# A change to a kernel

A Trainium2 kernel in raw Bass. Each change is traced through the code before it is run; then its result is given, and at the end why.

## The inputs

The reference program's inputs, by name, type and shape:

~~~text
x: float32 [4, 512, 512]
itok_BxS_13_99985: int32 [4, 512]
ctx_2048: float32 [4, 512, 512]
mask_Bx1xS2_ff0: float32 [4, 1, 512]
L0_attn_Wl: float32 [512, 640]
L0_attn_bl: float32 [640]
L0_attn_Wr: float32 [512, 640]
L0_attn_br: float32 [640]
L0_attn_conv_w: float32 [4, 1, 640]
L0_attn_conv_b: float32 [640]
L0_attn_Wa: float32 [640, 640]
L0_attn_ba: float32 [640]
L0_attn_Wi: float32 [640, 640]
L0_attn_bi: float32 [640]
L0_attn_lam: float32 [640]
L0_attn_Wo: float32 [640, 512]
L0_attn_bo: float32 [512]
L0_ffn_router_w: float32 [64, 512]
L0_ffn_router_bias: float32 [64]
L0_ffn_gate_w: float32 [64, 128, 512]
L0_ffn_up_w: float32 [64, 128, 512]
L0_ffn_down_w: float32 [64, 512, 128]
L0_ffn_sh_gate_w: float32 [2, 512, 512]
L0_ffn_sh_up_w: float32 [2, 512, 512]
L0_ffn_sh_down_w: float32 [2, 512, 512]
L1_attn_Wq: float32 [512, 512]
L1_attn_Wk: float32 [512, 512]
L1_attn_Wv: float32 [512, 512]
L1_attn_Wo: float32 [512, 512]
L1_ffn_ln1_w: float32 [512]
L1_ffn_ln2_w: float32 [512]
L1_ffn_kv_d_w: float32 [512, 128]
L1_ffn_q_d_w: float32 [512, 128]
L1_ffn_k_u_w: float32 [128, 256]
L1_ffn_v_u_w: float32 [128, 512]
L1_ffn_q_u_w: float32 [128, 256]
L1_ffn_rope_k_w: float32 [512, 256]
L1_ffn_rope_q_w: float32 [128, 256]
L1_ffn_o_w: float32 [512, 512]
L1_ffn_sh_gate: float32 [512, 256]
L1_ffn_sh_up: float32 [512, 256]
L1_ffn_sh_down: float32 [256, 512]
L1_ffn_r_gate: float32 [7, 512, 256]
L1_ffn_r_up: float32 [7, 512, 256]
L1_ffn_r_down: float32 [7, 256, 512]
L1_ffn_router_w: float32 [512, 7]
L1_ffn_router_b: float32 [7]
~~~

## The kernel

This version passes the check below. Parts that the changes do not touch are left out, as marked.

~~~python
from contextlib import ExitStack, contextmanager
import numpy as np
import concourse.bass as bass
from concourse import mybir
P = 128
B, S, D = 4, 512, 512
TOKENS = B * S
TILES = TOKENS // P
KD = D // P
HID = 640
KH = HID // P
EPS = 1e-5
# ... lines 13 to 23 left out
        self.engine, self.semaphore, self.n = engine, semaphore, 0
# ... lines 25 to 36 left out
    for now, following in zip(numbers, numbers[1:] + [None]):
# ... lines 38 to 57 left out
W_BYTES = 4 * 4 * KD * D
WEIGHT_ROOM = (W_BYTES + 3 * 4 * KH * HID) // 4
def next_place(nc):
    return -(-nc.sbuf_base // 32) * 32
def rglru_layer(nc, d, x1, route, place, expert_sums, ident):
    with stage_of(nc) as ctx:
        def sb(name, shape, dt=F32):
            return ctx.enter_context(nc.sbuf_tensor("A_" + name, shape, dt))
        def sb_at(offset, name, shape, dt=F32):
            return nc.alloc_sbuf_tensor_at("A_" + name, shape, dt, offset=offset).ap()
        def sb_twice(name, shape, other, other_shape, dt=F32, other_dt=F32):
            offset = next_place(nc)
            return sb(name, shape, dt), sb_at(offset, other, other_shape, other_dt)
        def sem(name):
            return stage_semaphore(nc, ctx, "A_" + name)
# ... lines 73 to 81 left out
        xT, x_lo = sb_twice("xT", [P, KD, S], "x_lo", [P, KD, S], other_dt=F32R)
        xrow_last, x_hi = sb_twice("xrow_last", [P, KD, D], "x_hi", [P, KD, S], other_dt=F32R)
# ... lines 84 to 94 left out
        w_b, w_b_hi, w_b_lo, who, row, tile_expert = route
        ps = ctx.enter_context(nc.psum_tensor("A_ps", [P, 8, 512], F32))
        E, T = EXPERTS_B, TILES
        tok, tokf, myself = sb("tok", [P, T], I32), sb("tokf", [P, T]), sb("myself", [P, T], I32)
        before, ones, count_up = sb("before", [P, P]), sb("ones", [P, P]), sb("count_up", [P, TILES_B + 1])
# ... lines 100 to 109 left out
        vec_in, x_in, xr_in, xr_last_in, out_done = (sem(n) for n in ("vec_in", "x_in", "xr_in", "xr_last_in", "out_done"))
# ... lines 111 to 118 left out
        x_hi_ready, x_lo_ready, u_hi_ready, u_lo_ready = (sem(n) for n in ("x_hi_ready", "x_lo_ready", "u_hi_ready", "u_lo_ready"))
# ... lines 120 to 231 left out
        def _(act):
# ... lines 233 to 236 left out
            def high_x(b):
                act.wait_ge(x_in, b * 16)
                nc.scalar.copy(x_hi, xT[:]).then_inc(x_hi_ready, 1)
# ... lines 240 to 321 left out
        def _(pe):
            def product(out, w_hi, w_lo, m, x_hi, x_lo, chunks, first_of=None):
                now = slice(m * P, (m + 1) * P)
# ... lines 325 to 369 left out
            def gates(b):
# ... lines 371 to 373 left out
                middle = 0 < b < B - 1
# ... lines 375 to 432 left out
        def _(dve):
# ... lines 434 to 466 left out
            def low_x(b):
                dve.wait_ge(x_hi_ready, b)
                nc.vector.tensor_tensor(flat(x_lo), flat(xT[:]), flat(x_hi).bitcast(F32), ALU.subtract).then_inc(x_lo_ready, 1)
# ... lines 470 to 622 left out
EXPERTS_B = 4
# ... lines 624 to 626 left out
def tokenid_expert_layer(nc, d, x1, x2, c_scale, c_quant, route, ident):
    with stage_of(nc) as ctx:
        def sb(name, shape, dt=F32):
            return ctx.enter_context(nc.sbuf_tensor("B_" + name, shape, dt))
        def sem(name):
            return stage_semaphore(nc, ctx, "B_" + name)
        def sems(name):
            return [sem(f"{name}{j}") for j in range(AHEAD)]
        E, AHEAD = EXPERTS_B, 5
        _, w_hi, w_lo, who, row, tile_expert = route
# ... lines 637 to 639 left out
        xg = [sb(f"xg{j}", [P, D]) for j in range(AHEAD)]
        res, y = ([sb(f"{n}{j}", [P, D]) for j in range(AHEAD)] for n in ("res", "y"))
        x_hi, x_lo, h_hi, h_lo = ([sb(f"{n}{j}", [P, KD, P], F32R) for j in (0, 1)] for n in ("x_hi", "x_lo", "h_hi", "h_lo"))
# ... lines 643 to 645 left out
        ps = ctx.enter_context(nc.psum_tensor("B_ps", [P, 8, 512], F32))
# ... lines 647 to 703 left out
        def _(act):
# ... lines 705 to 710 left out
            def high_x(n):
                act.wait_ge(x_turned, n + 1)
                if n >= 2:
                    act.wait_ge(product1, n - 1)
                nc.scalar.copy(x_hi[n % 2][:], ps[:, n % 2, :].rearrange("p (k m) -> p k m", k=KD)).then_inc(x_hi_ready, 1)
# ... lines 716 to 730 left out
            for n in range(TILES_B + 1):
# ... lines 732 to 739 left out
                b, part = part_of_c(n + 1)
# ... lines 741 to 802 left out
        def _(dve):
            steps = Steps(dve, dve_step)
            def low_x(n):
                dve.wait_ge(x_hi_ready, n + 1)
                if n >= 2:
                    dve.wait_ge(product1, n - 1)
                nc.vector.tensor_tensor(x_lo[n % 2][:], ps[:, n % 2, :].rearrange("p (k m) -> p k m", k=KD), x_hi[n % 2][:].bitcast(F32),
                                        ALU.subtract).then_inc(x_lo_ready, 1)
            def low_h(n):
# ... lines 812 to 814 left out
                nc.vector.tensor_tensor(h_lo[n % 2][:], ps[:, 4 + n % 2, :].rearrange("p (k m) -> p k m", k=KD), h_hi[n % 2][:].bitcast(F32),
                                        ALU.subtract).then_inc(h_lo_ready, 1)
# ... lines 817 to 843 left out
            def quantise_c(b, part):
                now = c[:, b]
# ... lines 846 to 851 left out
                else:
                    if b:
                        dve.wait_ge(c_stored, 16 * b)
                    nc.vector.tensor_tensor(cq[:], now, big[:], ALU.subtract).then_inc(c_ready, 1)
                    dve.wait_ge(c_ready, b + 1)
            low_x(0)
            for n in range(TILES_B):
# ... lines 859 to 862 left out
                b, part = part_of_c(n)
# ... lines 864 to 874 left out
E_C, K_C, F_C, CAP = 64, 4, 128, 64
PAIRS = E_C // 2
SHARED, F_SHARED = 2, 512
# ... lines 878 to 886 stand in the diff
    STEPS = UNITS * 2 * KF
    LATE = STEPS - LATE_UNITS * 2 * KF
    LOADS = [range(i, min(i + 3, TILES)) for i in range(0, TILES, 3)]
    def step_of(n):
        unit, i = divmod(n, 2 * KF)
# ... lines 892 to 903 stand in the diff
            return [sem(f"{name}{j}") for j in range(n)]
# ... lines 905 to 924 stand in the diff
        share, place, kept, slotf, drop = (sb(n, [P, K_C, GROUP]) for n in ("share", "place", "kept", "slotf", "drop"))
        sloti, pairi, half = (sb(n, [P, K_C, GROUP], I32) for n in ("sloti", "pairi", "half"))
        twice = sb("twice", [P, TILES], I32)
        address = sb("address", [P, B, K_C, GROUP], I32)
        power, stats, mv, rstd, shift = sb("power", [P, GROUP]), sb("stats", [P, 6]), sb("mv", [P, TILES, 2]), sb("rstd", [P, TILES]), sb("shift", [P, TILES])
        before32, ones32 = picked[:, 0].rearrange("p t e -> p (t e)")[:, 0:P], picked[:, 1].rearrange("p t e -> p (t e)")[:, 0:P]
# ... lines 931 to 938 stand in the diff
                             "placed", "address_ready"))
        scattered, gathered, stored = sem("scattered"), sems("gathered"), sems("stored")
        xg_turned, xgT_ready, gated, th_ready, hid_ready, hid_turned, hidT_ready, y_in_psum, y_ready = (
            sem(n) for n in ("xg_turned", "xgT_ready", "gated", "th_ready", "hid_ready", "hid_turned", "hidT_ready",
                             "y_in_psum", "y_ready"))
        gate_s, up_s, th_s_ready, gu_ready, hs_ready, down_s, added = (
            sem(n) for n in ("gate_s", "up_s", "th_s_ready", "gu_ready", "hs_ready", "down_s", "added"))
        sums_in, summed, var_ready, rstd_ready, shift_ready, normal = (
            sems("sums_in", RING), sem("summed"), sem("var_ready"), sem("rstd_ready"), sem("shift_ready"), sem("normal"))
# ... lines 948 to 950 left out
        def _(sp):
            sp.dma_start(acc[:, 0:4, :], x2[0:S, :].rearrange("(t p) n -> p t n", p=P)).then_inc(x_in[0], 16)
            for n, t in (("moe_router", router), ("moe_bias", bias), ("myself", myself)):
                sp.dma_start(t[:], d[n]).then_inc(consts_in, 16)
# ... lines 955 to 975 stand in the diff
            for j, tiles in enumerate(LOADS):
                if j >= RING:
                    sp.wait_ge(summed, LOADS[j - RING][-1] + 1)
                n = len(tiles)
                sp.dma_start(ring[j % RING][:].rearrange("p e n -> p (e n)")[:, 0:2 * n * D].rearrange("p (t n) -> p t n", t=n),
                             sums.rearrange("(t p h) d -> p t (h d)", p=P, h=2)[:, tiles[0]:tiles[0] + n, :]
                             ).then_inc(sums_in[j % RING], 16)
        @block.gpsimd
        def _(pool):
# ... lines 985 to 988 left out
            pool.wait_ge(cleared, 16)
            pool.wait_ge(consts_in, 16 * 6)
# ... lines 991 to 998 left out
            pool.wait_ge(slots_in, 16)
# ... lines 1000 to 1027 left out
        def _(act):
            def keep_xT(b):
                for k in range(KD):
                    act.wait_ge(x_turned, b * KD + k + 1)
                    nc.scalar.copy(xT[:, k, b * S:(b + 1) * S], ps[:, 4 + k % 2, :]).then_inc(xT_ready, 1)
            def exponentials(b):
                act.wait_ge(max_ready, b + 1)
                for t in range(GROUP):
# ... lines 1036 to 1042 stand in the diff
                    act.wait_ge(gate_s, m + 1)
                    if m >= 2:
# ... lines 1045 to 1050 stand in the diff
                    act.wait_ge(gated, q - 1)
                nc.scalar.copy(xgT[q % 2][:], ps[:, 4, :].rearrange("p (k m) -> p k m", k=KD)).then_inc(xgT_ready, 1)
            def gate(q):
                act.wait_ge(gated, q + 1)
# ... lines 1055 to 1057 left out
            def result(q):
                act.wait_ge(y_in_psum, q + 1)
                if q >= 2:
                    act.wait_ge(stored[q % 2], 16 * (q // 2))
                else:
                    act.wait_ge(slots_in, 16)
                nc.scalar.activation(y[q % 2][:], ps[:, 7, :], ACT.Copy, scale=of_slot[:, q, 2:3].bitcast(F32)).then_inc(y_ready, 1)
            def normalise(t):
                act.wait_ge(shift_ready, t + 1)
# ... lines 1067 to 1079 stand in the diff
                    exponentials(3)
            for q in range(-2, PAIRS + 1):
# ... lines 1082 to 1095 stand in the diff
                normalise(t)
        @block.tensor
        def _(pe):
            def turn_batch(b):
                pe.wait_ge(x_in[b], 16)
                for k in range(KD):
                    if b * KD + k >= 2:
                        pe.wait_ge(xT_ready, b * KD + k - 1)
# ... lines 1104 to 1107 left out
            def logits(b):
                pe.wait_ge(xT_ready, (b + 1) * KD)
                if b >= 2:
                    pe.wait_ge(placed, b - 1)
                for t in range(GROUP):
                    for k in range(KD):
                        last = nc.tensor.matmul(ps[:, 6 + b % 2, t * E_C:(t + 1) * E_C],
                                                xT[:, k, (b * GROUP + t) * P:(b * GROUP + t + 1) * P],
                                                router[:, k, :], start=(k == 0), stop=(k == KD - 1))
                last.then_inc(logits_ready, 1)
            def places(b):
                pe.wait_ge(mask_ready, b + 1)
                pe.wait_ge(exp_ready, b + 1)
                nc.tensor.matmul(ps[:, 6 + b % 2, 0:W], before[:], mask16[:].rearrange("p t e -> p (t e)"), start=True, stop=False)
                nc.tensor.matmul(ps[:, 6 + b % 2, 0:W], ones[:], earlier[:].rearrange("p t e -> p (t e)"), start=False,
# ... lines 1123 to 1154 stand in the diff
                if q == 0:
                    pe.wait_ge(hs_ready, EARLY_STEPS // (2 * KF) * KF + min(EARLY_STEPS % (2 * KF), KF))
                else:
                    pe.wait_ge(xgT_ready, q)
                for k in range(KD):
                    last = nc.tensor.transpose(ps[:, 4, k * P:(k + 1) * P], xg[q % 2][:, k * P:(k + 1) * P], ident[:])
                last.then_inc(xg_turned, 1)
            def gates(q):
                pe.wait_ge(xgT_ready, q + 1)
                pe.wait_ge(ring_in[q % RING], 16 * (q // RING + 1))
# ... lines 1165 to 1171 left out
                last.then_inc(gated, 1)
            def turn_hidden(q):
                pe.wait_ge(hid_ready, q + 1)
                if q >= 1:
                    pe.wait_ge(hidT_ready, q)
                else:
                    pe.wait_ge(placed, B)
# ... lines 1179 to 1184 stand in the diff
                    last = nc.tensor.matmul(ps[e * CAP:(e + 1) * CAP, 7, :], hidT[q % 2][:, e * CAP:(e + 1) * CAP],
                                            ring[q % RING][:, e, KD * 2 * F_C:], start=True, stop=True)
                last.then_inc(y_in_psum, 1)
            turn_batch(0)
            pe.wait_ge(consts_in, 16 * 6)
# ... lines 1190 to 1208 left out
            for q in range(-2, PAIRS + 1):
# ... lines 1210 to 1215 left out
                if 0 <= q < PAIRS:
# ... lines 1217 to 1219 left out
            pe.wait_ge(xgT_ready, PAIRS)
            pe.wait_ge(hid_ready, PAIRS)
            for n in range(LATE, STEPS):
                shared_step(n)
# ... lines 1224 to 1230 stand in the diff
                steps.after(nc.vector.tensor_tensor(biased[:], scores, bias[:].unsqueeze(1).to_broadcast([P, GROUP, E_C]), ALU.add))
                if b >= 1:
                    dve.wait_ge(exp_ready, b)
                nc.vector.tensor_reduce(neg_max[:], scores, AX_X, ALU.max, negate=True).then_inc(max_ready, 1)
                for t in range(GROUP):
                    last = nc.vector.max(best[:, t, :], biased[:, t, :])
# ... lines 1237 to 1256 left out
            def share_out(b):
# ... lines 1258 to 1279 left out
                nc.vector.tensor_tensor(entry[:, tiles, :, 1].rearrange("p t k -> p k t"), half[:],
                                        twice[:, tiles].unsqueeze(1).to_broadcast([P, K_C, GROUP]), ALU.bitwise_or)
                nc.vector.scalar_tensor_tensor(out=entry[:, tiles, :, 2].bitcast(F32).rearrange("p t k -> p k t"), in0=share[:],
                                               scalar=0.5, in1=total[:].unsqueeze(1).to_broadcast([P, K_C, GROUP]),
                                               op0=ALU.mult, op1=ALU.mult)
                steps.after(nc.vector.tensor_scalar(sloti[:], sloti[:], P - 1, None, ALU.bitwise_and))
# ... lines 1286 to 1296 stand in the diff
                    dve.wait_ge(gu_ready, m + 1)
                    dve.wait_ge(up_s, m + 1)
                    if i == 0 and unit:
# ... lines 1300 to 1312 stand in the diff
                    dve.wait_ge(hid_turned, q - 1)
                steps.after(nc.vector.scalar_tensor_tensor(out=hid[q % 2][:], in0=th[q % 2][:], scalar=1.0, in1=ps[:, 5, 0:F_C],
                                                           op0=ALU.add, op1=ALU.mult))
                nc.vector.tensor_tensor(hid[q % 2][:], hid[q % 2][:], ps[:, 5, F_C:2 * F_C], ALU.mult).then_inc(hid_ready, 1)
            def keep_hidden(q):
                dve.wait_ge(hid_turned, q + 1)
                if q >= 2:
                    dve.wait_ge(y_in_psum, q - 1)
                nc.vector.tensor_copy(hidT[q % 2][:], ps[:, 6, 0:P]).then_inc(hidT_ready, 1)
            def sum_rows(t):
                if t % 3 == 0:
                    dve.wait_ge(sums_in[t // 3 % RING], 16 * (t // 3 // RING + 1))
                steps.after(nc.vector.tensor_tensor(acc[:, t, :], acc[:, t, :], sums_of(t, 0), ALU.add))
                nc.vector.tensor_tensor(acc[:, t, :], acc[:, t, :], sums_of(t, 1), ALU.add).then_inc(summed, 1)
# ... lines 1327 to 1331 left out
            def shifts(part, first, n):
                dve.wait_ge(rstd_ready, part + 1)
                nc.vector.scalar_tensor_tensor(out=shift[:, first:first + n], in0=mv[:, first:first + n, 0], scalar=-1.0,
                                               in1=rstd[:, first:first + n], op0=ALU.mult, op1=ALU.mult).then_inc(shift_ready, n)
            dve.wait_ge(consts_in, 16 * 6)
            nc.vector.memset(so_far[:], 0.0)
            nc.vector.tensor_scalar(twice[:], myself[:], 2, None, ALU.mult)
            nc.vector.tensor_copy(entry[:, :, :, 0], myself[:].unsqueeze(2).to_broadcast([P, TILES, K_C]))
            nc.vector.tensor_copy(before[:], before32)
            nc.vector.tensor_copy(ones[:], ones32).then_inc(converted, 1)
# ... lines 1342 to 1356 stand in the diff
            share_out(2)
            shared_step(6)
            shared_step(7)
            pick(3)
            shared_step(8)
            choose(3)
            shared_step(9)
# ... lines 1364 to 1400 left out
def window_attention_layer(nc, d, rows, amax_row, ident):
    FIRST, LAST, SLOTS = -3, CHUNKS + 1, 8
# ... lines 1403 to 1422 left out
    for i in range(FIRST, LAST + 1):
# ... lines 1424 to 1426 left out
        for at in range(2 * SLOTS):
            many = max(len(pieces), 2 * SLOTS)
            now = [piece for piece in pieces[at * many // (2 * SLOTS):(at + 1) * many // (2 * SLOTS)] if piece]
# ... lines 1430 to 1433 left out
    with stage_of(nc) as ctx:
        def sb(name, shape, dt=F32):
            return ctx.enter_context(nc.sbuf_tensor("D_" + name, shape, dt))
        def sem(name):
            return stage_semaphore(nc, ctx, "D_" + name)
        mask = sb("mask", [P, 256])
        wq, wk, wv, wo = (sb(n, [P, KD, D]) for n in ("wq", "wk", "wv", "wo"))
        x = [rows[:, 4 * b:4 * b + 4, :] for b in range(B)]
        xT = sb("xT", [P, KD, S])
# ... lines 1443 to 1454 left out
        ps = ctx.enter_context(nc.psum_tensor("D_ps", [P, 8, 512], F32))
# ... lines 1456 to 1459 left out
        x_turned, xT_ready, qk_ready, hi_ready, rest_ready, mid_ready, lo_ready = (
# ... lines 1461 to 1509 left out
        def _(pool):
# ... lines 1511 to 1520 left out
            def cut(n, s):
                kb, at = s % 4, n * SLOTS + s
                for pair in (0, 1):
                    now = probs[at % 2][:, 2 * pair:2 * pair + 2, :]
# ... lines 1525 to 1540 left out
        def _(act):
# ... lines 1542 to 1551 left out
            def middle(m):
# ... lines 1553 to 1565 left out
            def exponentials(n, s):
                kb, at = s % 4, n * SLOTS + s
                w = 256 if kb < 3 else 128
                for pair in (0, 1):
                    unit = 2 * at + pair
# ... lines 1571 to 1605 left out
        def _(pe):
            def fill(kind, n, k):
                j = number[kind, n]
                bank = j % 2
# ... lines 1610 to 1643 left out
            def scores_for_max(n, u):
                t, c, unit = u // 4, n % 4, n * 16 + u
# ... lines 1646 to 1661 left out
            def scores_for_exp(n, s):
# ... lines 1663 to 1667 left out
                for pair in (0, 1):
                    unit = 2 * (n * SLOTS + s) + pair
                    if unit >= 3:
                        pe.wait_ge(exp_ready, unit - 2)
                    bank = ps[:, 4 + unit % 3, :]
# ... lines 1673 to 1722 left out
        def _(dve):
# ... lines 1724 to 1732 left out
            def maximum(n, u):
                t = u // 4
                first = 0 if t else 128
                unit = n * 16 + u
# ... lines 1737 to 1741 left out
                for h in (0, 1):
                    head = u % 4 * 2 + h
                    now = ps[:, 2 + u % 2, h * 256 + first:(h + 1) * 256]
# ... lines 1745 to 1769 left out
            def add(n):
                b, t = divmod(n, 4)
                dve.wait_ge(out_ready, n + 1)
                row = x[b][:, t, :]
# ... lines 1774 to 1778 left out
            def normalise(n):
                b, t = divmod(n, 4)
                dve.wait_ge(rstd_ready, n + 1)
                row = x[b][:, t, :]
# ... lines 1783 to 1817 left out
def fp8_layer(nc, d, x, amax_row, c_scale, c_quant, ident, late, first_normed, load_constants):
    with stage_of(nc) as ctx:
        def sb(name, shape, dt=F32):
            return ctx.enter_context(nc.sbuf_tensor("E_" + name, shape, dt))
        def sem(name):
            return stage_semaphore(nc, ctx, "E_" + name)
        ident16 = sb("ident16", [P, P], BF16)
        minus_mean, variance, rstd = late
        mask = sb("mask", [P, B, D])
# ... lines 1827 to 1834 left out
        ps = ctx.enter_context(nc.psum_tensor("E_ps", [P, 4, 512], F32))
# ... lines 1836 to 2009 left out
N_EXPERTS, F_LAT, TOP_K = 8, 256, 2
# ... lines 2011 to 2014 left out
GROUP = 4
def latent_layer(nc, d, acc, amax_row, c_scale, c_quant, ident, out):
    with stage_of(nc) as ctx:
        def sb(name, shape, dt=F32):
            return ctx.enter_context(nc.sbuf_tensor("G_" + name, shape, dt))
# ... lines 2020 to 2030 left out
        shared_gate, shared_up = (spare[:, j * KD * F_LAT:(j + 1) * KD * F_LAT].rearrange("p (k f) -> p k f", k=KD) for j in (0, 1))
# ... lines 2032 to 2037 left out
            def sem(name):
                return stage_semaphore(nc, constants, "F_" + name)
# ... lines 2040 to 2071 left out
def latent_attention(nc, d, weights, arrivals, late, ctx, acc, hT, at_all, ident, ln2, spare, shared, places, choices, table, sums, normed):
    CHUNKS = B * GROUP
    FIRST, LAST, SLOTS = -3, CHUNKS, 6
# ... lines 2075 to 2112 left out
        return KD if kind in ("low", "out", "logits", "gate", "up") or (kind == "rope" and n % 2) else 1
# ... lines 2114 to 2116 left out
    for i in range(FIRST, LAST + 1):
# ... lines 2118 to 2120 left out
        for at in range(2 * SLOTS):
            room += ROOM[at % 4] / (sum(ROOM) * SLOTS / 2)
            now = []
# ... lines 2124 to 2148 left out
    def sb(name, shape, dt=F32):
        return ctx.enter_context(nc.sbuf_tensor("F_" + name, shape, dt))
    def sem(name):
        return stage_semaphore(nc, ctx, "F_" + name)
# ... lines 2153 to 2157 left out
    mask, ones = sb("mask", [P, P], BF16), sb("ones", [P, P], BF16)
# ... lines 2159 to 2161 left out
    xT = spare[:, 4 * D:4 * D + KD * S].rearrange("p (k q) -> p k q", k=KD)
# ... lines 2163 to 2175 left out
    R = E - 1
# ... lines 2177 to 2181 left out
    carry, chosen = (mask32[:, j * 64:j * 64 + 8 * R].rearrange("p (e j) -> p e j", e=R) for j in (0, 1))
# ... lines 2183 to 2186 left out
    shared_gate, shared_up, shared_down = shared
    total = sb("total", [P, 4, 1])
    ps = ctx.enter_context(nc.psum_tensor("F_ps", [P, 8, 512], F32))
    stored, m_stacked = sem("stored"), sem("m_stacked")
    shared_in = sem("shared_in")
# ... lines 2192 to 2196 left out
    mean_ready, rms_ready, xn_ready, x_turned, xT_ready, low_in_psum, low_ready = (sem(n) for n in (
        "mean_ready", "rms_ready", "xn_ready", "x_turned", "xT_ready", "low_in_psum", "low_ready"))
    raw_in_psum, raw_ready, plain_ready, turned_in_psum, turned_taken, full_ready, nope_in_psum, nope_ready, feature_ready = (
        sem(n) for n in ("raw_in_psum", "raw_ready", "plain_ready", "turned_in_psum", "turned_taken", "full_ready", "nope_in_psum",
                         "nope_ready", "feature_ready"))
# ... lines 2202 to 2476 left out
                last = nc.tensor.matmul(bank, (shared_gate if kind == "gate" else shared_up)[:, k, m * P:(m + 1) * P],
                                        hT[:, u, k, :], start=(k == 0), stop=(k == KD - 1))
# ... lines 2479 to 2633 left out
            nc.vector.scalar_tensor_tensor(out=th[n % MF][:], in0=th[n % MF][:], scalar=1.0, in1=bank_of("gate", n),
                                           op0=ALU.add, op1=ALU.mult).then_inc(gu_ready, 1)
# ... lines 2636 to 2639 left out
            nc.vector.tensor_tensor(hid[u][:, m, :], th[m][:], bank_of("up", n), ALU.mult).then_inc(hid_ready, 1)
# ... lines 2641 to 2745 left out
def latent_experts(nc, d, ctx, acc, hT, high_place, ident, ln2, shared, places, choices, table, sums, normed, out):
    def sb(name, shape, dt=F32):
        return ctx.enter_context(nc.sbuf_tensor("G_" + name, shape, dt))
    def sem(name):
        return stage_semaphore(nc, ctx, "G_" + name)
    E = N_EXPERTS
    R, T = E - 1, TOP_K * TILES
    shared_gate, shared_up, shared_down = shared
# ... lines 2754 to 2758 left out
    ps = ctx.enter_context(nc.psum_tensor("G_ps", [P, 8, 512], F32))
# ... lines 2760 to 2763 left out
    place = next_place(nc)
# ... lines 2765 to 2777 left out
        place = next_place(nc)
        hid = [sb(f"hid{j}", [P, MF, S]) for j in (0, 1)]
        x_hi = [nc.alloc_sbuf_tensor_at(f"G_x_hi{j}", [P, KD, P], F32R, offset=place + j * 4 * KD * P).ap() for j in (0, 1)]
        scattered, gathered_who, row_ready, w_ready, whoT_ready, who_turned, who_ready = (sem(n) for n in (
            "scattered", "gathered_who", "row_ready", "w_ready", "whoT_ready", "who_turned", "who_ready"))
        gated, th_ready, hid_ready, down_ready, added = (sem(n) for n in ("gated", "th_ready", "hid_ready", "down_ready", "added"))
        down_in_place, high_ready = sem("down_in_place"), sem("high_ready")
        dve_step = sem("dve_step2")
        xg, y = ([sb(f"{n}{j}", [P, D]) for j in (0, 1)] for n in ("xg", "y"))
        place = next_place(nc)
        xgT = [sb(f"xgT{j}", [P, KD, P]) for j in (0, 1)]
        x_lo = [nc.alloc_sbuf_tensor_at(f"G_x_lo{j}", [P, KD, P], F32R, offset=place + j * 4 * KD * P).ap() for j in (0, 1)]
        place = next_place(nc)
# ... lines 2791 to 2794 left out
        x_hi_ready, x_lo_ready = ([sem(f"{n}{j}") for j in (0, 1)] for n in ("x_hi_ready", "x_lo_ready"))
        (gathered, x_turned, xT_ready, product1, tile_th_ready, tile_hid_ready, hid_turned, hidT_ready, product2, y_ready, stored) = (
            [sem(f"{n}{j}") for j in (0, 1)] for n in ("gathered", "x_turned", "xT_done", "product1_", "tile_th_ready",
                                                       "tile_hid_ready", "hid_turned", "hidT_ready", "product2_",
                                                       "tile_y", "stored"))
# ... lines 2800 to 2897 left out
            def high_x(i, c):
                a = c % 2
                act.wait_ge(xT_ready[a], done(i, c))
                nc.scalar.copy(x_hi[a], xgT[a][:]).then_inc(x_hi_ready[a], 1)
# ... lines 2902 to 3082 left out
            def low_x(i, c):
                a = c % 2
                dve.wait_ge(x_hi_ready[a], done(i, c))
                nc.vector.tensor_tensor(x_lo[a], xgT[a][:], x_hi[a].bitcast(F32), ALU.subtract).then_inc(x_lo_ready[a], 1)
# ... lines 3087 to 3140 left out
def program(nc, d, out):
# ... lines 3142 to 3146 left out
    with ExitStack() as held:
        place = next_place(nc)
        whole = held.enter_context(nc.sbuf_tensor("weights", [P, WEIGHT_ROOM], F32))
        w = nc.alloc_sbuf_tensor_at("B_w", [P, EXPERTS_B, KD, D], F32, offset=place).ap()
        w_lo = nc.alloc_sbuf_tensor_at("B_w_lo", [P, EXPERTS_B, KD, D], F32R, offset=place).ap()
        w_hi = nc.alloc_sbuf_tensor_at("B_w_hi", [P, EXPERTS_B, KD, D], F32R, offset=place + W_BYTES).ap()
        route = [w, w_hi, w_lo] + [held.enter_context(nc.sbuf_tensor("B_" + n, shape, I32)) for n, shape in (
# ... lines 3154 to 3178 left out
    gate, up = (f(n).transpose(0, 2, 1).reshape(PAIRS, 2, KD, P, F_C).transpose(0, 3, 1, 2, 4) for n in ("gate_w", "up_w"))
# ... lines 3180 to 3237 left out
~~~

## The check

Each version is built for the chip and then run in the instruction-level simulator with its race detector on. The run must end, and the outputs must be finite and agree with the reference within bounds. A version can fail by a data race, a semaphore race, a deadlock, NaN or inf, wrong values, a read of memory that it has not written, or a refusal by the build. The simulator fills memory that was never written with NaN and refuses most reads of bytes that still belong to an earlier tile. The race detector takes semaphore waits and drains, with what follows from them, as order. Queue order serves between TensorE's matmuls and transposes, except in the row-tile case below; on another engine it does not order a compute instruction's write after an earlier compute instruction's read, whatever the distance. It also counts as data races, when nothing orders them, two engines on one PSUM bank and 32-partition quadrant, reads included; two matmuls from different row tiles of one tiling mode into one bank and quadrant; and two Pool instructions in which different Q7 cores both read or both write the same 16 partitions, the cores being counted from each operand's start partition. A wait on an engine's compute instruction covers its earlier compute instructions. Most reads of SBUF or PSUM bytes last written under another tensor's name are refused, padding included.

## Change 1, to the kernel above

~~~diff
--- before.py
+++ after.py
@@ -878,9 +878,9 @@
 KF = F_SHARED // P
 DROPPED = 1 << 16
 UNITS = B * SHARED
-EARLY_STEPS = 20
+EARLY_STEPS = 24
 LATE_UNITS = 2
-RING = 4
+RING = 3
 def moe_layer(nc, d, x2, acc, sums, ident):
     GROUP = 4
     W = GROUP * E_C
@@ -892,12 +892,18 @@
         return unit, i // KF, i % KF
     def side_by_side(n):
         return n < EARLY_STEPS or n >= LATE
+    def pair_at(n):
+        return (n - EARLY_STEPS) * PAIRS // (LATE - EARLY_STEPS)
     middle = {}
     for n in range(EARLY_STEPS, LATE):
-        middle.setdefault((n - EARLY_STEPS) * PAIRS // (LATE - EARLY_STEPS), []).append(n)
+        middle.setdefault(pair_at(n), []).append(n)
+    HALF = B * KF
+    LAST_GATE, LAST_DOWN = (B - 1) * 2 * KF + KF - 1, B * 2 * KF - 1
     with stage_of(nc) as ctx:
         def sb(name, shape, dt=F32):
             return ctx.enter_context(nc.sbuf_tensor("C_" + name, shape, dt))
+        def sb_at(place, name, shape, dt):
+            return nc.alloc_sbuf_tensor_at("C_" + name, shape, dt, offset=place).ap()
         def sem(name):
             return stage_semaphore(nc, ctx, "C_" + name)
         def sems(name, n=2):
@@ -905,20 +911,36 @@
         slots = nc.dram_tensor("slots", (E_C * CAP, 3), I32).ap()
         ps = ctx.enter_context(nc.psum_tensor("C_ps", [P, 8, 512], F32))
         xT = sb("xT", [P, KD, TOKENS])
-        w_shared = [sb(n, [P, KD, SHARED * F_SHARED]) for n in ("gate_shared", "up_shared")]
-        down_shared = sb("down_shared", [P, SHARED * KF, D])
+        place = next_place(nc)
+        w_shared = [sb(n, [P, KD, F_SHARED]) for n in ("gate_shared", "up_shared")]
+        w_lo = [sb_at(place + i * 4 * KD * F_SHARED, n, [P, KD, F_SHARED], F32R) for i, n in enumerate(("gate_lo", "up_lo"))]
+        w_hi = [sb(n, [P, KD, F_SHARED], F32R) for n in ("gate_hi", "up_hi")]
+        place = next_place(nc)
+        down_shared, down_lo = sb("down_shared", [P, KF, D]), sb_at(place, "down_lo", [P, KF, D], F32R)
+        down_hi = sb("down_hi", [P, KF, D], F32R)
+        x_hi, x_lo = sb("x_hi", [P, KD, S], F32R), sb("x_lo", [P, KD, S], F32R)
         ring = [sb(f"ring{r}", [P, 2, 3 * 512]) for r in range(RING)]
-        th_s, gu_s, hs = [sb(f"th_s{j}", [P, 512]) for j in (0, 1)], sb("gu_s", [P, 512]), sb("hs", [P, KF, 512])
-        xg, xgT, y = [sb(f"xg{j}", [P, D]) for j in (0, 1)], [sb(f"xgT{j}", [P, KD, P]) for j in (0, 1)], [sb(f"y{j}", [P, D]) for j in (0, 1)]
+        th_s, gu_s = [sb(f"th_s{j}", [P, 512]) for j in (0, 1)], sb("gu_s", [P, 512])
+        place = next_place(nc)
+        hs, hs_lo = sb("hs", [P, KF, 512]), sb_at(place, "hs_lo", [P, KF, 512], F32R)
+        hs_hi = sb("hs_hi", [P, KF, 512], F32R)
+        place_xg = next_place(nc)
+        xg, xgT = [sb(f"xg{j}", [P, D]) for j in (0, 1)], [sb(f"xgT{j}", [P, KD, P]) for j in (0, 1)]
+        place_y = next_place(nc)
+        y = [sb(f"y{j}", [P, D]) for j in (0, 1)]
+        place_th = next_place(nc)
         th, hid, hidT = ([sb(f"{n}{j}", [P, P]) for j in (0, 1)] for n in ("th", "hid", "hidT"))
+        per_choice = [P, K_C, GROUP, E_C]
+        chosen, picked = (sb_at(place_xg + i * 4 * K_C * W, n, per_choice, F32) for i, n in enumerate(("chosen", "picked")))
+        biased = sb_at(place_y, "biased", [P, GROUP, E_C], F32)
+        expd = [sb_at(place_y + 4 * W, "expd0", [P, GROUP, E_C], F32), sb_at(place_th, "expd1", [P, GROUP, E_C], F32)]
+        mask = sb_at(place_th + 4 * W, "mask", [P, GROUP, E_C], F32)
         before, ones = sb("before", [P, P], BF16), sb("ones", [P, P], BF16)
         router, count_up, bias = sb("router", [P, KD, E_C]), sb("count_up", [P, E_C]), sb("bias", [P, E_C])
         myself, of_slot = sb("myself", [P, TILES], I32), sb("of_slot", [P, PAIRS, 3], I32)
         empty = y[1][:, 0:PAIRS * 3].bitcast(I32).rearrange("p (n o) -> p n o", o=3)
         entry = sb("entry", [P, TILES, K_C, 3], I32)
-        biased, expd = sb("biased", [P, GROUP, E_C]), [sb(f"expd{j}", [P, GROUP, E_C]) for j in (0, 1)]
-        chosen, picked = (sb(n, [P, K_C, GROUP, E_C]) for n in ("chosen", "picked"))
-        mask, so_far = sb("mask", [P, GROUP, E_C]), sb("so_far", [P, E_C])
+        so_far = sb("so_far", [P, E_C])
         mask16, earlier = sb("mask16", [P, GROUP, E_C], BF16), sb("earlier", [P, GROUP, E_C], BF16)
         neg_max, total = sb("neg_max", [P, GROUP]), sb("total", [P, GROUP])
         best, best_at, at = sb("best", [P, GROUP, 8]), sb("best_at", [P, GROUP, 8], U32), sb("at", [P, K_C, GROUP])
@@ -931,8 +953,11 @@
         def sums_of(tile, half):
             i = tile % 3 * 2 + half
             return ring[tile // 3 % RING][:].rearrange("p e n -> p (e n)")[:, i * D:(i + 1) * D]
-        consts_in, shared_in, down_in, cleared, slots_in = (sem(n) for n in ("consts_in", "shared_in", "down_in", "cleared", "slots_in"))
-        x_in, ring_in = sems("x_in", B), sems("ring_in", RING)
+        consts_in, down_in, cleared, slots_in = (sem(n) for n in ("consts_in", "down_in", "cleared", "slots_in"))
+        shared_in, w_hi_ready, w_lo_ready = sems("shared_in"), sems("w_hi_ready"), sems("w_lo_ready")
+        down_hi_ready, down_lo_ready, x_hi_ready, x_lo_ready, hs_hi_ready, hs_lo_ready = (sem(n) for n in (
+            "down_hi_ready", "down_lo_ready", "x_hi_ready", "x_lo_ready", "hs_hi_ready", "hs_lo_ready"))
+        x_in, ring_in, ring_down_in = sems("x_in", B), sems("ring_in", RING), sems("ring_down_in", RING)
         empty_ready, converted = sem("empty_ready"), sem("converted")
         x_turned, xT_ready, logits_ready, max_ready, exp_ready, mask_ready, place_ready, placed, address_ready = (
             sem(n) for n in ("x_turned", "xT_ready", "logits_ready", "max_ready", "exp_ready", "mask_ready", "place_ready",
@@ -955,21 +980,46 @@
             sp.dma_start(before32, d["before"]).then_inc(consts_in, 16)
             sp.dma_start(ones32, d["ones"]).then_inc(consts_in, 16)
             sp.dma_start(count_up[:], d["count_up"][:, 0:E_C]).then_inc(consts_in, 16)
+            def load_gates(part, half):
+                sp.dma_start(w_shared[part][:], d["moe_sh_" + ("gate", "up")[part]].rearrange("(k p) f -> p k f", p=P)
+                             [:, :, half * F_SHARED:(half + 1) * F_SHARED]).then_inc(shared_in[part], 16)
+            def load_down(half):
+                sp.dma_start(down_shared[:], d["moe_sh_down"].rearrange("(k p) n -> p k n", p=P)[:, half * KF:(half + 1) * KF, :]
+                             ).then_inc(down_in, 16)
+            def load_pair_gates(q):
+                sp.dma_start(ring[q % RING][:, :, 0:2 * KD * F_C], d["moe_experts"][q][:, :, 0:2 * KD * F_C]
+                             ).then_inc(ring_in[q % RING], 16)
+            def load_pair_down(q):
+                sp.dma_start(ring[q % RING][:, :, 2 * KD * F_C:], d["moe_experts"][q][:, :, 2 * KD * F_C:]
+                             ).then_inc(ring_down_in[q % RING], 16)
+            load_gates(0, 0)
             for b in range(1, B):
                 sp.dma_start(acc[:, b * 4:b * 4 + 4, :], x2[b * S:(b + 1) * S, :].rearrange("(t p) n -> p t n", p=P)
                              ).then_inc(x_in[b], 16)
+                if b == 1:
+                    load_gates(1, 0)
             sp.wait_ge(empty_ready, 1)
             sp.dma_start(slots.rearrange("(p n) o -> p (n o)", p=P), empty.rearrange("p n o -> p (n o)")).then_inc(cleared, 16)
-            for w, n in zip(w_shared, ("gate", "up")):
-                sp.dma_start(w[:], d["moe_sh_" + n].rearrange("(k p) f -> p k f", p=P)).then_inc(shared_in, 16)
-            sp.dma_start(down_shared[:], d["moe_sh_down"].rearrange("(k p) n -> p k n", p=P)).then_inc(down_in, 16)
+            load_down(0)
             for q in range(RING):
-                sp.dma_start(ring[q][:], d["moe_experts"][q]).then_inc(ring_in[q], 16)
+                load_pair_gates(q)
+                load_pair_down(q)
             sp.wait_ge(scattered, 16 * K_C * TILES)
             sp.dma_start(of_slot[:].rearrange("p n o -> p (n o)"), slots.rearrange("(p n) o -> p (n o)", p=P)).then_inc(slots_in, 16)
-            for q in range(RING, PAIRS):
-                sp.wait_ge(y_in_psum, q - RING + 1)
-                sp.dma_start(ring[q % RING][:], d["moe_experts"][q]).then_inc(ring_in[q % RING], 16)
+            for q in range(RING, PAIRS + 2):
+                if q == pair_at(LAST_GATE) + 1 + RING:
+                    sp.wait_ge(up_s, HALF)
+                    load_gates(0, 1)
+                    load_gates(1, 1)
+                if q == pair_at(LAST_DOWN) + 1 + RING:
+                    sp.wait_ge(down_s, HALF)
+                    load_down(1)
+                if q < PAIRS:
+                    sp.wait_ge(gated, q - RING + 1)
+                    load_pair_gates(q)
+                if RING <= q - 2:
+                    sp.wait_ge(y_in_psum, q - 2 - RING + 1)
+                    load_pair_down(q - 2)
             sp.wait_ge(y_in_psum, PAIRS)
             for j in (0, 1):
                 sp.wait_ge(stored[j], 16 * (PAIRS // 2))
@@ -1036,7 +1086,19 @@
                     last = nc.scalar.activation(expd[b % 2][:, t, :], ps[:, 6 + b % 2, t * E_C:(t + 1) * E_C], ACT.Exp,
                                                 bias=neg_max[:, t:t + 1])
                 last.then_inc(exp_ready, 1)
-            def shared_gate(n):
+            def high_of_gates(part, half):
+                act.wait_ge(shared_in[part], 16 * (half + 1))
+                nc.scalar.copy(w_hi[part][:], w_shared[part][:]).then_inc(w_hi_ready[part], 1)
+            def high_of_down(half):
+                act.wait_ge(down_in, 16 * (half + 1))
+                nc.scalar.copy(down_hi[:], down_shared[:]).then_inc(down_hi_ready, 1)
+            def high_x(unit):
+                b = unit % B
+                act.wait_ge(xT_ready, (b + 1) * KD)
+                if unit:
+                    act.wait_ge(up_s, unit * KF)
+                nc.scalar.copy(x_hi[:], xT[:, :, b * S:(b + 1) * S]).then_inc(x_hi_ready, 1)
+            def shared_step(n):
                 unit, down, i = step_of(n)
                 if not down:
                     m = unit * KF + i
@@ -1045,6 +1107,16 @@
                         act.wait_ge(gu_ready, m - 1)
                     bank = 4 * (m % 2) if side_by_side(n) else 0
                     nc.scalar.activation(th_s[m % 2][:], ps[:, bank, :], ACT.Tanh, scale=0.5).then_inc(th_s_ready, 1)
+                    act.wait_ge(hs_ready, m + 1)
+                    nc.scalar.copy(hs_hi[:, i, :], hs[:, i, :]).then_inc(hs_hi_ready, 1)
+                elif i == 0 and unit + 1 < UNITS:
+                    high_x(unit + 1)
+                if n == LAST_GATE + 2:
+                    high_of_gates(0, 1)
+                if n == LAST_GATE + 3:
+                    high_of_gates(1, 1)
+                if n == LAST_DOWN + 3:
+                    high_of_down(1)
             def turned(q):
                 act.wait_ge(xg_turned, q + 1)
                 if q >= 2:
@@ -1067,13 +1139,17 @@
                 nc.scalar.activation(acc[:, t, :], acc[:, t, :], ACT.Identity, bias=shift[:, t:t + 1],
                                      scale=rstd[:, t:t + 1]).then_inc(normal, 1)
             keep_xT(0)
+            high_of_gates(0, 0)
+            high_x(0)
             keep_xT(1)
             exponentials(0)
+            high_of_gates(1, 0)
             keep_xT(2)
             exponentials(1)
             keep_xT(3)
+            high_of_down(0)
             for n in range(EARLY_STEPS):
-                shared_gate(n)
+                shared_step(n)
                 if n == 2:
                     exponentials(2)
                 if n == 7:
@@ -1082,14 +1158,14 @@
                 if q + 2 < PAIRS:
                     turned(q + 2)
                 for n in middle.get(q, []):
-                    shared_gate(n)
+                    shared_step(n)
                 if 0 <= q + 1 < PAIRS:
                     gate(q + 1)
                 if 0 <= q - 1:
                     result(q - 1)
             at_late = {LATE + 8: range(0, 4), LATE + 9: range(4, 8), LATE + 11: range(8, 12)}
             for n in range(LATE, STEPS):
-                shared_gate(n)
+                shared_step(n)
                 for t in at_late.get(n, ()):
                     normalise(t)
             for t in range(12, TILES):
@@ -1123,32 +1199,39 @@
                                  stop=True).then_inc(place_ready, 1)
             def shared_step(n):
                 unit, down, i = step_of(n)
-                g, s = divmod(unit, SHARED)
+                half = unit // B
                 if not down:
                     m = unit * KF + i
                     two = side_by_side(n) and n != LATE
                     bank = 4 * (m % 2) if side_by_side(n) else 0
-                    if n == 0:
-                        pe.wait_ge(shared_in, 32)
-                    pe.wait_ge(xT_ready, B * KD)
-                    f = s * F_SHARED + i * P
+                    now = slice(i * P, (i + 1) * P)
+                    pe.wait_ge(x_hi_ready, unit + 1)
                     for part, used, done in ((0, gu_ready, gate_s), (1, hs_ready, up_s)):
                         if m - two >= 1:
                             pe.wait_ge(used, m - two)
+                        pe.wait_ge(w_hi_ready[part], half + 1)
                         for k in range(KD):
-                            last = nc.tensor.matmul(ps[:, bank + part, :], w_shared[part][:, k, f:f + P],
-                                                    xT[:, k, g * S:(g + 1) * S], start=(k == 0), stop=(k == KD - 1))
+                            nc.tensor.matmul(ps[:, bank + part, :], w_hi[part][:, k, now], x_hi[:, k, :], start=(k == 0), stop=False)
+                        pe.wait_ge(x_lo_ready, unit + 1)
+                        for k in range(KD):
+                            nc.tensor.matmul(ps[:, bank + part, :], w_hi[part][:, k, now], x_lo[:, k, :], start=False, stop=False)
+                        pe.wait_ge(w_lo_ready[part], half * KF + i + 1)
+                        for k in range(KD):
+                            last = nc.tensor.matmul(ps[:, bank + part, :], w_lo[part][:, k, now], x_hi[:, k, :], start=False, stop=(k == KD - 1))
                         last.then_inc(done, 1)
                 else:
                     c = unit * KF + i
-                    if n == KF:
-                        pe.wait_ge(down_in, 16)
+                    now = slice(i * P, (i + 1) * P)
+                    pe.wait_ge(down_hi_ready, half + 1)
                     if c >= 2:
                         pe.wait_ge(added, c - 1)
                     for m in range(KF):
-                        pe.wait_ge(hs_ready, unit * KF + (m + 1 if i == 0 else KF))
-                        last = nc.tensor.matmul(ps[:, 2 + c % 2, :], hs[:, m, i * P:(i + 1) * P],
-                                                down_shared[:, s * KF + m, :], start=(m == 0), stop=(m == KF - 1))
+                        pe.wait_ge(hs_hi_ready, unit * KF + (m + 1 if i == 0 else KF))
+                        nc.tensor.matmul(ps[:, 2 + c % 2, :], hs_hi[:, m, now], down_hi[:, m, :], start=(m == 0), stop=False)
+                        pe.wait_ge(down_lo_ready, half * KF + m + 1)
+                        nc.tensor.matmul(ps[:, 2 + c % 2, :], hs_hi[:, m, now], down_lo[:, m, :], start=False, stop=False)
+                        pe.wait_ge(hs_lo_ready, unit * KF + (m + 1 if i == 0 else KF))
+                        last = nc.tensor.matmul(ps[:, 2 + c % 2, :], hs_lo[:, m, now], down_hi[:, m, :], start=False, stop=(m == KF - 1))
                     last.then_inc(down_s, 1)
             def turn(q):
                 pe.wait_ge(gathered[q % 2], 16 * (q // 2 + 1))
@@ -1179,6 +1262,7 @@
                 nc.tensor.transpose(ps[:, 6, 0:P], hid[q % 2][:], ident[:]).then_inc(hid_turned, 1)
             def down(q):
                 pe.wait_ge(hidT_ready, q + 1)
+                pe.wait_ge(ring_down_in[q % RING], 16 * (q // RING + 1))
                 if q >= 1:
                     pe.wait_ge(y_ready, q)
                 for e in (0, 1):
@@ -1224,7 +1308,6 @@
         @block.vector
         def _(dve):
             steps = Steps(dve, dve_step)
-            per_choice = [P, K_C, GROUP, E_C]
             def pick(b):
                 scores = ps[:, 6 + b % 2, 0:W].rearrange("p (t e) -> p t e", t=GROUP)
                 dve.wait_ge(logits_ready, b + 1)
@@ -1286,11 +1369,30 @@
                 steps.after(nc.vector.scalar_tensor_tensor(out=sloti[:], in0=sloti[:], scalar=float(PAIRS),
                                                            in1=pairi[:], op0=ALU.mult, op1=ALU.add))
                 nc.vector.tensor_tensor(address[:, b], sloti[:], drop[:], ALU.add).then_inc(address_ready, 1)
+            def low_of_gates(part, half, m):
+                dve.wait_ge(w_hi_ready[part], half + 1)
+                now = slice(m * P, (m + 1) * P)
+                nc.vector.tensor_tensor(w_lo[part][:, :, now], w_shared[part][:, :, now], w_hi[part][:, :, now].bitcast(F32), ALU.subtract
+                                        ).then_inc(w_lo_ready[part], 1)
+            def low_of_down(half, m):
+                dve.wait_ge(down_hi_ready, half + 1)
+                nc.vector.tensor_tensor(down_lo[:, m, :], down_shared[:, m, :], down_hi[:, m, :].bitcast(F32), ALU.subtract
+                                        ).then_inc(down_lo_ready, 1)
+            def low_x(unit):
+                b = unit % B
+                dve.wait_ge(x_hi_ready, unit + 1)
+                nc.vector.tensor_tensor(x_lo[:], xT[:, :, b * S:(b + 1) * S], x_hi[:].bitcast(F32), ALU.subtract).then_inc(x_lo_ready, 1)
+            def low_hs(m):
+                dve.wait_ge(hs_hi_ready, m + 1)
+                nc.vector.tensor_tensor(hs_lo[:, m % KF, :], hs[:, m % KF, :], hs_hi[:, m % KF, :].bitcast(F32), ALU.subtract
+                                        ).then_inc(hs_lo_ready, 1)
             def shared_step(n):
                 unit, down, i = step_of(n)
                 if not down:
                     m = unit * KF + i
                     bank = 4 * (m % 2) if side_by_side(n) else 0
+                    if side_by_side(n) and i:
+                        low_hs(m - 1)
                     dve.wait_ge(th_s_ready, m + 1)
                     nc.vector.scalar_tensor_tensor(out=gu_s[:], in0=th_s[m % 2][:], scalar=1.0,
                                                    in1=ps[:, bank, :], op0=ALU.add, op1=ALU.mult).then_inc(gu_ready, 1)
@@ -1300,13 +1402,25 @@
                         dve.wait_ge(down_s, unit * KF)
                     nc.vector.tensor_tensor(hs[:, i, :], gu_s[:], ps[:, bank + 1, :], ALU.mult).then_inc(hs_ready, 1)
                     dve.wait_ge(hs_ready, m + 1)
+                    if not side_by_side(n):
+                        low_hs(m)
                 else:
                     c = unit * KF + i
-                    row = acc[:, unit // SHARED * GROUP + i, :]
+                    row = acc[:, unit % B * GROUP + i, :]
+                    if side_by_side(n) and i == 0:
+                        low_hs(unit * KF + KF - 1)
                     dve.wait_ge(down_s, c + 1)
                     nc.vector.scalar_tensor_tensor(out=row, in0=ps[:, 2 + c % 2, :], scalar=0.5, in1=row,
                                                    op0=ALU.mult, op1=ALU.add).then_inc(added, 1)
                     dve.wait_ge(added, c + 1)
+                    if i == 1 and unit + 1 < UNITS:
+                        low_x(unit + 1)
+                if n in (LAST_GATE + 2, LAST_GATE + 3):
+                    for m in range(KF):
+                        low_of_gates(n - LAST_GATE - 2, 1, m)
+                if n == LAST_DOWN + 3:
+                    for m in range(KF):
+                        low_of_down(1, m)
             def hidden(q):
                 dve.wait_ge(th_ready, q + 1)
                 if q >= 2:
@@ -1342,15 +1456,26 @@
             dve.wait_ge(converted, 1)
             pick(0)
             choose(0)
+            low_of_gates(0, 0, 0)
+            low_x(0)
+            low_of_gates(1, 0, 0)
+            low_of_gates(0, 0, 1)
+            low_of_gates(1, 0, 1)
             pick(1)
             share_out(0)
             shared_step(0)
+            low_of_gates(0, 0, 2)
+            low_of_gates(1, 0, 2)
             choose(1)
             shared_step(1)
+            low_of_gates(0, 0, 3)
+            low_of_gates(1, 0, 3)
             share_out(1)
             shared_step(2)
             pick(2)
             shared_step(3)
+            for m in range(KF):
+                low_of_down(0, m)
             choose(2)
             shared_step(4)
             shared_step(5)
~~~

### Trace

1. The diff, hunk by hunk.
   - Constants: `EARLY_STEPS` 20→24, `RING` 4→3, new `pair_at`, `HALF`, `LAST_GATE`, `LAST_DOWN`, `sb_at`.
   - Buffers: shared weights are held a half at a time, each as a raw/low overlay plus a high copy; `x_hi`, `x_lo`, `hs_hi`, `hs_lo` are added; routing buffers are overlaid on `xg`, `xgT`, `y`, `th`, `hid`.
   - Semaphores: per-part `shared_in`, hi/lo ready semaphores, `ring_down_in`.
   - SP: loads are split into gates and down, with second halves loaded mid-loop.
   - ACT: `high_of_gates`, `high_of_down`, `high_x`, and an `hs_hi` copy in each gate step.
   - PE: three products per shared matmul; the `shared_in`, `down_in` and `xT_ready` waits are removed; a `ring_down_in` wait is added.
   - DVE: `low_*` helpers, `row` indexed by `unit % B`, calls woven into the prologue.

2. Constants. `KF`=4, `UNITS`=8, `STEPS`=64, `LATE`=48, `HALF`=16, `LAST_GATE`=27, `LAST_DOWN`=31. `pair_at(27)`=3·32//24=4 and `pair_at(31)`=7·32//24=9. `EARLY_STEPS` is now three whole units, so no pending `low_hs` crosses a mode change.

3. Space, as a difference in bytes per partition. Gate/up weights go from 32768 to 16384 raw plus 16384 high. Down weights stay at 16384 in all. `x_hi` and `x_lo` add 16384, the ring loses 12288, `hs_hi` adds 8192, and the overlays save 3072+8192+1024=12288. The net is 0, so space does not change.

4. Overlay sizes. `chosen` and `picked` take 8192 bytes, and `xg0..xgT1` hold 8192. `biased` and `expd0` take 2048, which is `y[0]`; `empty` sits in `y[1]`. `expd1` and `mask` take 2048 over `th0,th1,hid0,hid1`. Can a pair write land on live routing data? The SP line `sp.wait_ge(scattered, 16 * K_C * TILES)` precedes the `slots_in` load, Pool waits `slots_in`, and `address_ready` is the last DVE write of each `share_out`. `result` waits `slots_in` for its first two. The gather itself, and what it does for empty slots, lies in left-out lines; no fault is charged there.

5. Ring with three slots. At q=3 SP waits `gated`≥1 and loads gates 3 into slot 0. At q=5 it waits `gated`≥3, loads gates 5, waits `y_in_psum`≥1, and loads down 3. At q=33 it loads down 31. PE waits `ring_down_in` at 16·(q//3+1). Each second increment follows a PE completion that itself followed the first wait. The final sums use 3072 floats per slot and `RING` consistently.

6. Second weight halves. At q=8 SP waits `up_s`≥16, the last gate step of unit 3, which runs in iteration 4. `w_lo` occupies the same bytes as `w_shared`; all PE reads of it for half 0 are under `up_s` 16. ACT at n=29 (iteration 6) waits `shared_in[0]`≥32. By then ACT has passed `result(4)`, so `y_in_psum`≥5, while SP before q=8 needs `gated`≥5 and `y_in_psum`≥3. That does not cycle. The down half: q=13 waits `down_s`≥16, ACT n=34 runs in iteration 13, and SP through q=12 needs `gated`≥10 and `y_in_psum`≥8; `result(11)` has already shown 12. The reload is under the name `down_shared`, and ACT and DVE read it under that name.

7. `hs`, `hs_hi`, `hs_lo`. DVE writes `hs[:, i]` after `down_s` for the previous unit, ACT copies after `hs_ready` m+1, and DVE subtracts in place after `hs_hi_ready` m+1. A new `hs_hi` write follows `hs_ready`, hence follows PE's reads. In the first unit DVE runs `low_hs(0)`, `low_hs(1)`, `low_hs(2)` at steps 1–3 and `low_hs(3)` at step 4 before waiting `down_s`; PE's down step waits `hs_lo_ready` 1..4. There is no cycle.

8. `x_hi` and `x_lo`. `high_x(1)` waits `up_s`≥4, so PE has finished unit 0, `x_lo` included; `low_x(1)` waits `x_hi_ready`≥2. These are ordered.

9. Removed wait `pe.wait_ge(xT_ready, B * KD)`, value 16. Did it guard only `xT`? The turns of x land in banks 4 and 5: `keep_xT` copies from `ps[:, 4 + k % 2, :]`. A side-by-side step uses `bank = 4 * (m % 2)`, so step 1 (m=1) writes gates to bank 4 and up to bank 5. The old wait also meant that all sixteen ACT reads of banks 4 and 5 were over.

10. What does PE hold at step 1 now? `x_hi_ready`≥1 and `w_hi_ready[0]`≥1 come after only `keep_xT(0)` on ACT. `w_hi_ready[1]`≥1, taken in step 0, comes after `exponentials(0)`, before `keep_xT(2)`. `x_lo_ready` 1 and `w_lo_ready` 1 or 2 come from DVE before `pick(1)`. The test `m - two >= 1` gives 0 for m=1, so neither `gu_ready` nor `hs_ready` is waited.

11. Do the turns close it? In `turn_batch(3)` the last transpose waits `xT_ready` at 3·4+3−1=14. Copies 15 (bank 4) and 16 (bank 5) remain unproved. `logits(2)` would prove 12. `places(1)` would prove `exp_ready` 2, which ACT issues before `keep_xT(3)`, but also `mask_ready` 2, which DVE gives after its step 0, hence after ACT's `th_s` of step 0 and `keep_xT(3)`: issued ahead of step 1 it would prove 16. `logits(3)` would prove 16, but it needs `placed`≥2, and DVE's order has `choose(1)` after step 0 and `pick(3)` only after step 7. The interleaving in PE's prologue is left out; with `places(1)` not ahead of step 1 and `logits(3)` near its consumer nothing proves 16 before step 1.

12. The consequence. ACT's reads of banks 4 and 5 for k=2,3 of batch 3, and PE's first matmuls of step 1 into those banks, have no wait between them. ACT's `th_s` for step 0 does follow `keep_xT(3)`, but of the waits in PE's `shared_step` the first that carries it is `gu_ready`≥1 at m=2, one step late. The Trainium skill's PSUM page says engines on one bank and quadrant must be kept apart by semaphores, reads included. Elapsed time in step 0's 24 matmuls is not such an order.

13. Remaining places. `row` with `unit % B * GROUP + i` matches the new unit order (half outermost, batch `unit % B`). The three products in each bank start once and stop once. `turn(0)` waits `hs_ready` 12, so banks 4 and 5 are free there.

14. Weighing. The loads, overlays and halves hold in the printed lines. The one gap is the lost bank 4/5 protection at step 1, which a race detector working from waits should report on any timing, short of an earlier PE wait in the unseen prologue. The forecast is a PSUM data race.

Verdict before the run: it fails with a data race (chance of passing: 17 in 100).

### Result

The version failed with a data race.

~~~text
PsumBankConflict: PSUM bank conflict (core 0): PE WRITE(C_ps) and the earlier Activation READ(C_ps) both use PSUM bank 4, partitions 0-31, and nothing orders them: the earlier instruction is Activation instruction #322 and engine PE is only synchronized with Activation instructions through #321.
Prior Instruction I-5667 : ACT TensorCopy wait:S[C_x_turned]>=15 out=[dt.float32@C_xT_set+5632:[[8192, 128], [1, 512]]] in=[dt.float32@C_ps_set+2048:[[4096, 128], [1, 512]]]  update:S[C_xT_ready]++1
Current Instruction I-6340 :  PE Matmult wait:S[C_w_hi_ready0]>=1 out=[dt.float32@C_ps_set+2048:[[4096, 128], [1, 512]]] in=[dt.float32r@C_x_hi_set:[[2048, 128], [1, 512]], dt.float32r@C_gate_hi_set+128:[[2048, 128], [1, 128]]] start_tensor_calc=True stop_tensor_calc=False tile_size=(128, 128) tile_position=(0, 0) 
~~~

## Trying a fix

Steps 9 to 12 found it. The message's `x_turned`≥15 belongs to Activation #322, copy 15 of `keep_xT(3)`, reading bank 4; PE is ordered only through #321. PE's `w_hi_ready0`≥1 write is step 1's gate matmul. PE must wait `xT_ready`≥16 before step 1, covering bank 5 too.

~~~diff
--- before.py
+++ after.py
@@ -1206,4 +1206,6 @@
                     bank = 4 * (m % 2) if side_by_side(n) else 0
                     now = slice(i * P, (i + 1) * P)
+                    if n == 1:
+                        pe.wait_ge(xT_ready, B * KD)
                     pe.wait_ge(x_hi_ready, unit + 1)
                     for part, used, done in ((0, gu_ready, gate_s), (1, hs_ready, up_s)):
~~~

The count 16 puts copies 15 and 16, hence banks 4 and 5, before step 1's writes; step 0 uses banks 0 and 1 and may still start early. The old kernel took this wait in step 0, so all turns were issued by then, and `keep_xT(3)` needs nothing from step 1. Space is unchanged. The risk lies in faults hidden so far: the overlays against left-out Pool lines, and `hs_lo_ready` against the left-out prologue order. Chance of passing: 77 in 100.

The patched version passed the check.

The pass confirms that a wait for 16 ahead of step 1 removes the race and brings no deadlock, and that the feared hidden faults do not show in this check. It settles nothing about the chip. The patch cures the fault, and step 0's own waits stay as the change made them; how early it starts depends on PE's prologue, which is left out. One wording is loose: "copy 15 of `keep_xT(3)`" is the 15th copy in all, since `keep_xT(3)` makes four. For bank 4 alone 15 would do; bank 5 needs 16.

## Why change 1 failed

Before the change `pe.wait_ge(xT_ready, B * KD)` stood in every gate step and also kept banks 4 and 5 apart from `keep_xT`'s reads. The check's rule on one bank and quadrant decides the case. The Trainium skill's PSUM page agrees: TensorE writes and ScalarE reads collide there, with an error and wrong data. A chip would be exposed whenever the two overlap; how often is not run.

The trace in hindsight. Steps 9 to 12 decided it. Step 11 left the PE prologue open; the result settles that nothing there proves copy 15 before step 1. The clash of copy 16 with bank 5, also claimed, is likely but is not the pair named; the wait in the patched version covers it too.

Step 8 is false in "PE has finished unit 0": `up_s`≥4 covers only its gate steps 0 to 3, and the down steps 4 to 7 may still be to come. They do not read `x_hi` or `x_lo`, so its ordering stands.

The zero net space, the counts at q=8 and q=13 and the 24 matmuls in step 0 hold on recounting. Step 4 left the gather to unseen lines, and the pass of the patched version shows no fault there in this check.

To carry over. When a rewrite drops a semaphore wait because its data operand is now guarded by another semaphore, list every PSUM bank whose earlier readers that wait also covered, and check that the first new write to each bank still has a wait reaching the last such read.
